# A change to a kernel

A Trainium2 kernel in raw Bass. Each change is traced through the code before it is run; then its result is given, and at the end why.

## The kernel

This version passes the check below. Parts that the changes do not touch are left out, as marked.

~~~python
from contextlib import ExitStack, contextmanager
import concourse.bass as bass
from concourse import mybir
ALU = mybir.AluOpType
ACT = mybir.ActivationFunctionType
F32 = mybir.dt.float32
I32 = mybir.dt.int32
U32 = mybir.dt.uint32
AX = mybir.AxisListType.X
P = 128
D = 256
KT = D // P
LN_EPS = 1e-5
# ... lines 14 to 19 stand in the diff
LO = 1 << LO_BITS
DROPPED = 4095
NOBODY = 8191
FLOOR = -1e30
START = -1e25
class Core:
    pass
class Stage:
    def __init__(self, nc, name):
        self.nc, self.name = nc, name
        self.stack = ExitStack()
        self.sems = []
    def sb(self, name, shape, dt=F32):
        return self.stack.enter_context(self.nc.sbuf_tensor(f"{self.name}_{name}", shape, dt))
    def sem(self, name):
        s = self.nc.alloc_semaphore(f"{self.name}_{name}")
        self.sems.append(s)
        return s
@contextmanager
def stage(nc, name):
    st = Stage(nc, name)
    yield st
    st.stack.close()
    nc.clear_and_free_semaphores(st.sems)
    nc.all_engine_barrier()
class Chain:
    def __init__(self, eng, sem):
        self.eng, self.sem, self.n = eng, sem, 0
    def __call__(self, ins):
        self.n += 1
        ins.then_inc(self.sem, 1)
        self.eng.wait_ge(self.sem, self.n)
    def add(self, ins):
        self.n += 1
        ins.then_inc(self.sem, 1)
# ... lines 55 to 59 left out
def when(eng, c, sem, value):
    eng.wait_ge(sem, value)
    eng.sem_inc(c.passed, 1)
def build_edge_table(nc, c, name, dst, src, weight, edges, half, table, base_row):
    NT = c.NT
    F = -(-edges // P)
    whole = edges // F
    rest = edges - whole * F
# ... lines 68 to 70 left out
    rows = table.shape[0]
    sorted_lo = nc.dram_tensor(f"{name}_sorted_lo", (1 + P * F, 2), I32, kind="Internal").ap()
    with stage(nc, name) as st:
        sb, sem = st.sb, st.sem
        dst_i, src_i = sb("dst_i", [P, F], I32), sb("src_i", [P, F], I32)
        pay = sb("pay", [P, F, 2], I32)
        prev = sb("prev", [P, F, 2], I32)
        digit, other = sb("digit", [P, F]), sb("other", [P, F])
        eq, run, pos, keep = sb("eq", [P, F]), sb("run", [P, F]), sb("pos", [P, F]), sb("keep", [P, F])
        pos_i = sb("pos_i", [P, F], I32)
        tmp_i = sb("tmp_i", [P, F], I32)
        pay_s, pos_s = sb("pay_s", [P, 2, half, 2], I32), sb("pos_s", [P, 2, half], I32)
# ... lines 83 to 86 left out
        peak = sb("peak", [LO, 2])
        before_i, before_f = sb("before_i", [P, 1], I32), sb("before_f", [P, 1])
        ordered, step, apart, descents = (sb(n, [P, 1]) for n in ("ordered", "step", "apart", "descents"))
        turns_f, turns_i = sb("turns_f", [1, 4]), sb("turns_i", [1, 4], I32)
        row, row2, row3 = sb("row", [1, LO]), sb("row2", [1, LO]), sb("row3", [1, LO])
        row_i = sb("row_i", [1, LO], I32)
        bases = sb("bases", [P, NT + 1])
        empty = sb("empty", [P, AT_ONCE * SLOTS, 2], I32)
        zrow = sb("zrow", [1, 2], I32)
        loaded, chain_sem, stored, counted = (sem(n) for n in ("loaded", "chain", "stored", "counted"))
# ... lines 97 to 99 left out
        ps = c.psum
        with nc.Block() as block:
            @block.sync
            def _(sp):
                def rows_of(tile, ap):
                    sp.wait_ge(cleared, 2)
                    sp.dma_start(tile[0:whole, :], ap[0:whole * F].rearrange("(p f) -> p f", f=F)).then_inc(loaded, 16)
                    if rest:
                        sp.dma_start(tile[whole:whole + 1, 0:rest],
                                     ap[whole * F:edges].rearrange("(a f) -> a f", a=1)).then_inc(loaded, 16)
                rows_of(dst_i, dst)
                rows_of(src_i, src)
                rows_of(tmp_i, weight)
                held = min(whole, P - 1)
                sp.dma_start(before_i[1:1 + held, :],
                             dst[0:held * F].rearrange("(p f) -> p f", f=F)[:, F - 1:F], allow_slow_non_contiguous=True).then_inc(loaded, 16)
                sp.dma_start(sorted_lo[0:1, :], zrow[:, :]).then_inc(stored, 16)
                def relay(second, n):
                    for a in range(2):
                        sp.sem_inc(free[second][a], 1)
                    with sp.Fori(0, n) as i:
                        for a in range(2):
                            when(sp, c, sent[second][a], (i + 1) * (16 * half))
                            sp.sem_inc(free[second][a], 1)
                sp.wait_ge(packed, 1)
                sp.dma_start(sorted_lo[1:1 + P * F, :].rearrange("(p f) w -> p f w", f=F), pay[:, :, :]).then_inc(stored, 16)
                sp.wait_ge(stored, 32)
                sp.wait_ge(known, 1)
                relay(0, sp.value_load(turns_i[0:1, 2:3], min_val=1, max_val=turns))
# ... lines 129 to 139 stand in the diff
            def _(dve):
                ch = Chain(dve, chain_sem)
                dve.memset(dst_i[:, :], DROPPED).then_inc(cleared, 1)
                dve.memset(src_i[:, :], 0)
                dve.memset(zrow[:, :], 0)
                dve.memset(before_i[:, :], 0)
                dve.memset(cnt[:, :], 0.0)
                dve.memset(empty[:, :, :], NOBODY)
                dve.memset(pos[:, :], 0.0)
                ch(dve.memset(tmp_i[:, :], 0))
                dve.sem_inc(cleared, 1)
                dve.wait_ge(loaded, (112 if rest else 64))
                ch(dve.tensor_scalar(other[:, :], src_i[:, :], float(c.N - 1), None, ALU.min))
                ch(dve.tensor_scalar(digit[:, :], dst_i[:, :], float(DROPPED), float(1 << NODE_BITS), ALU.min, ALU.mult))
                ch(dve.tensor_tensor(other[:, :], digit[:, :], other[:, :], ALU.add))
                ch.add(dve.tensor_copy(pay[:, :, 0], other[:, :]))
                ch.add(dve.tensor_copy(pay[:, :, 1], tmp_i[:, :]))
                ch(dve.tensor_scalar(digit[:, :], dst_i[:, :], float(DROPPED), None, ALU.min))
                dve.sem_inc(packed, 1)
                ch(dve.tensor_scalar(before_f[:, :], before_i[:, :], float(DROPPED), None, ALU.min))
                ch.add(dve.tensor_tensor(eq[:, 0:1], before_f[:, :], digit[:, 0:1], ALU.is_gt))
                ch(dve.tensor_tensor(eq[:, 1:F], digit[:, 0:F - 1], digit[:, 1:F], ALU.is_gt))
                ch(dve.tensor_reduce(descents[:, :], eq[:, :], AX, ALU.max))
# ... lines 163 to 167 left out
                for k, n in enumerate((LO, HI, turns)):
# ... lines 169 to 172 left out
                n_lo = dve.value_load(turns_i[0:1, 0:1], min_val=1, max_val=LO)
                n_hi = dve.value_load(turns_i[0:1, 1:2], min_val=1, max_val=HI)
                n_turns = dve.value_load(turns_i[0:1, 2:3], min_val=1, max_val=turns)
# ... lines 176 to 179 left out
                with dve.Fori(0, n_lo) as b:
                    ch.restart()
                    ch(dve.tensor_scalar(eq[:, :], digit[:, :], c.iota[:, bass.ds(b, 1)], None, ALU.is_equal))
                    ch(dve.tensor_reduce(cnt[:, bass.ds(b, 1)], eq[:, :], AX, ALU.add))
# ... lines 184 to 190 left out
                def positions(n):
                    with dve.Fori(0, n) as b:
# ... lines 193 to 195 left out
                        ch.add(dve.copy_predicated(pos[:, :], eq[:, :].bitcast(I32), run[:, :]))
                        ch.join()
                    ch.restart()
                def stage_out(second, n):
                    with dve.Fori(0, n) as i:
# ... lines 201 to 232 left out
                ch(dve.tensor_reduce(cum[:, 0:1], keep[:, :], AX, ALU.min))
                ch(dve.tensor_copy(allsame[:, :], cum[:, 0:1].broadcast_to([P, LO])))
                with dve.Fori(0, n_hi) as b:
# ... lines 236 to 254 left out
                with dve.Fori(0, NT) as b:
                    ch.restart()
                    ch(dve.scalar_tensor_tensor(run[:, :], digit[:, :], c.iota[:, bass.ds(b, 1)], pos[:, :], ALU.is_equal, ALU.mult))
                    ch(dve.tensor_reduce(cnt[:, bass.ds(b, 1)], run[:, :], AX, ALU.max))
# ... lines 259 to 262 left out
                ch(dve.tensor_reduce(peak[:, 0:1], peak_t[:, :], AX, ALU.max))
# ... lines 264 to 273 left out
                ch(dve.tensor_copy(base_row[:, 0:NT + 1], row3[:, 0:NT + 1]))
# ... lines 275 to 287 left out
                ch(dve.tensor_scalar(run[:, :], digit[:, :], float(NT), float(rows), ALU.is_ge, ALU.mult))
                ch(dve.tensor_tensor(pos[:, :], pos[:, :], run[:, :], ALU.add))
                with dve.Fori(0, NT) as b:
# ... lines 291 to 299 left out
            def _(pe):
# ... lines 301 to 303 left out
                pe.matmul(ps[:, 0, 0:LO], c.before[:, :], cnt[:, :], start=True, stop=True)
                pe.matmul(ps[:, 1, 0:LO], c.ones[:, :], cnt[:, :], start=True, stop=True).then_inc(mm, 1)
                pe.wait_ge(counted, 2)
                pe.transpose(ps[0:LO, 0, 0:P], last[:, :], c.ident[:, :])
                pe.transpose(ps[0:LO, 1, 0:P], allsame[:, :], c.ident[:, :]).then_inc(mm, 1)
                pe.wait_ge(counted, 3)
                pe.transpose(ps[:, 2, 0:LO], carry_t[:, :], c.ident[0:LO, 0:LO]).then_inc(mm, 1)
                pe.wait_ge(counted, 4)
                pe.transpose(ps[0:LO, 3, 0:P], cnt[:, :], c.ident[:, :]).then_inc(mm, 1)
                pe.wait_ge(counted, 5)
                pe.transpose(ps[0:1, 4, 0:LO], peak[:, 0:1], c.ident[0:LO, 0:LO]).then_inc(mm, 1)
# ... lines 315 to 317 left out
            def _(pool):
                pool.wait_ge(known, 1)
                n_turns = pool.value_load(turns_i[0:1, 2:3], min_val=1, max_val=turns)
                for second in range(2):
                    if second:
                        pool.wait_ge(emptied, 1)
                    with pool.Fori(0, turns if second else n_turns) as i:
                        for a in range(2):
                            when(pool, c, staged[second][a], i + 1)
                            for k in range(half):
                                pool.indirect_dma_start(
# ... lines 329 to 331 left out
                                    bounds_check=rows - 1 if second else P * F, oob_is_err=False).then_inc(sent[second][a], 16)
# ... lines 333 to 350 left out
def prepare(nc, c, name, src, weights, width, norm=True, bias=None, attend=None, transposed=False,
            hidden=None, rows=None, xn_rows=False, scores=None, neighbours=None, keep_xt=False, add=False, ready=None, add_xn=False):
    NB = c.NT // U
    H = attend[0] if attend else 0
    N = width + 2 * H
    row_width = (width + H) if not xn_rows else 2 * D
    with stage(nc, name) as st:
        sb, sem = st.sb, st.sem
        w = ready if ready is not None else sb("w", [P, KT, N])
        stats, moments, rstd = sb("stats", [P, U, 6]), sb("moments", [P, U, 2]), sb("rstd", [P, U])
        xn, xt = sb("xn", [P, U, D]), sb("xt", [P, U, D])
        out_rows = sb("rows", [P, U, row_width]) if rows is not None else None
# ... lines 363 to 368 left out
        if hidden:
            w1 = sb("w1", [P, KT, P])
            b1 = sb("b1", [P, 1])
            hid = sb("hid", [P, U, P])
        chain_sem, loaded, weighed, flipped_w = (sem(n) for n in ("chain", "loaded", "weighed", "flipped_w"))
# ... lines 374 to 382 left out
        stored = sem("stored")
        hidden_in, hidden_out = sem("hidden_in"), sem("hidden_out")
        varied, rooted = sem("varied"), sem("rooted")
        ps = c.psum
        loads = []
        if ready is None and not transposed:
# ... lines 389 to 401 left out
        if hidden:
            loads.append((w1[:, :, :], hidden[0].rearrange("(k p) n -> p k n", p=P)))
            loads.append((b1[:, :], hidden[1].rearrange("(p o) -> p o", o=1)))
        with nc.Block() as block:
            @block.sync
            def _(sp):
# ... lines 408 to 410 left out
                if rows is not None:
                    sp.sem_inc(stored, 1)
                    with sp.Fori(0, NB) as i:
# ... lines 414 to 416 left out
                        sp.dma_start(rows[bass.ds(i * (U * P), U * P), 0:row_width].rearrange("(j p) w -> p j w", p=P),
                                     out_rows[:, :, :]).then_inc(sent, 16)
                        when(sp, c, sent, (i + 1) * 16)
                        sp.sem_inc(stored, 1)
            @block.vector
            def _(dve):
# ... lines 423 to 426 left out
                if attend:
                    for a in range(2):
                        for k in range(KT):
                            ch(dve.tensor_tensor(prod[:, :], w[:, k, 0:width], vec[:, a, :], ALU.mult))
                            ch(dve.tensor_reduce(w[:, k, width + a * H:width + (a + 1) * H],
                                                 prod[:, :].rearrange("p (h d) -> p h d", h=H), AX, ALU.add))
# ... lines 433 to 437 left out
                dve.sem_inc(weighed, 1)
                ch.restart()
                with dve.Fori(0, NB) as i:
# ... lines 441 to 450 left out
                    if xn_rows:
                        when(dve, c, stored, i + 1)
                        ch(dve.tensor_copy(out_rows[:, :, D:2 * D], xn[:, :, :]))
                        dve.sem_inc(filled, 1)
                    for j in range(U):
                        t = i * U + j
                        when(dve, c, evacuated, t + U + 1) if rows is not None else when(dve, c, multiplied, t + 1)
                        if attend:
                            ch(dve.tensor_copy(c.er[:, bass.ds(t * 8, H)], ps[:, 3 + j, width + H:width + 2 * H]))
# ... lines 460 to 468 left out
            def _(pe):
                pe.sem_inc(flipped, 1)
                if transposed:
                    pe.wait_ge(loaded, 16 * len(loads))
                    for a in range(2):
                        for k in range(KT):
                            for n in range(KT):
                                ins = pe.transpose(ps[:, 2 * a + k, n * P:(n + 1) * P], raw[:, a, n, k * P:(k + 1) * P], c.ident[:, :])
                        ins.then_inc(flipped_w, 1)
                pe.wait_ge(weighed, 1)
                with pe.Fori(0, NB) as i:
                    when(pe, c, normed, i + 1)
                    when(pe, c, turned, i + 1)
                    for j in range(U):
                        for k in range(KT):
                            ins = pe.transpose(ps[:, j // 2, (j % 2) * D + k * P:(j % 2) * D + (k + 1) * P],
                                               xn[:, j, k * P:(k + 1) * P], c.ident[:, :])
                    ins.then_inc(flipped, 1)
                    when(pe, c, turned, i + 2)
                    if hidden:
                        for j in range(U):
                            when(pe, c, taken, i * U + j + 1)
                            for k in range(KT):
                                ins = pe.matmul(ps[:, 3 + j, 0:P], w1[:, k, :], xt[:, j, k * P:(k + 1) * P],
                                                start=(k == 0), stop=(k == KT - 1))
                            ins.then_inc(hidden_in, 1)
                    for j in range(U):
# ... lines 496 to 499 left out
                        else:
                            when(pe, c, taken, t + 1)
                            if rows is not None:
                                when(pe, c, evacuated, t + 1)
                            for k in range(KT):
                                ins = pe.matmul(ps[:, 3 + j, 0:N], xt[:, j, k * P:(k + 1) * P], w[:, k, 0:N],
                                                start=(k == 0), stop=(k == KT - 1 and bias is None))
                        if bias is not None:
                            ins = pe.matmul(ps[:, 3 + j, 0:N], c.ones[0:1, :], bias_row[:, :], start=False, stop=True)
                        ins.then_inc(multiplied, 1)
            @block.scalar
            def _(act):
                act.sem_inc(turned, 1)
                if rows is not None:
                    act.sem_inc(evacuated, U)
                with act.Fori(0, NB) as i:
# ... lines 516 to 521 left out
                    for q in range(3):
                        n = min(2, U - 2 * q)
                        ins = act.activation(xt[:, 2 * q:2 * q + n, :].rearrange("p u d -> p (u d)"), ps[:, q, 0:n * D], ACT.Copy)
                    ins.then_inc(turned, 1)
                    if hidden:
                        for j in range(U):
                            when(act, c, hidden_in, i * U + j + 1)
                            act.activation(hid[:, j, :], ps[:, 3 + j, 0:P], ACT.Relu, bias=b1[:, :]).then_inc(hidden_out, 1)
                    if rows is not None:
                        when(act, c, stored, i + 1)
                        for j in range(U):
                            when(act, c, multiplied, i * U + j + 1)
                            n = D if xn_rows else width + H
                            act.activation(out_rows[:, j, 0:n], ps[:, 3 + j, 0:n], ACT.Copy).then_inc(evacuated, 1)
            @block.gpsimd
            def _(pool):
                if keep_xt:
                    pool.sem_inc(kept, 1)
                    with pool.Fori(0, NB) as i:
                        when(pool, c, turned, i + 2)
                        pool.tensor_copy(c.xt[:, bass.ds(i * (U * D), U * D)], xt[:, :, :].rearrange("p u d -> p (u d)")).then_inc(kept, 1)
def attend_edges(nc, c, name, table, base_row, rows, H, DH, loops=False, tiny=0.0, bias=None, relu=False,
                 out=None, add=False, neighbours=None, fallback=False):
    VW = H * DH
    by_feature = neighbours is not None
    SC = 0 if by_feature else VW
    V0 = D if by_feature else 0
    RW = VW + H
# ... lines 550 to 575 stand in the diff
        valued, summed = sem("valued"), sem("summed")
        reset = sem("reset")
        need_self = loops or fallback
        ps = c.psum
        def tiles(eng, body, before=None, after=None):
            with eng.Fori(0, c.NT) as t:
                if before:
                    before(t)
                b0 = eng.value_load(base_row[0:1, bass.ds(t, 1)], min_val=0, max_val=blocks - 2)
                b1 = eng.value_load(base_row[0:1, bass.ds(t + 1, 1)], min_val=1, max_val=blocks - 1)
                with eng.Fori(b0, b1) as b:
                    body(t, b)
# ... lines 588 to 594 stand in the diff
        with nc.Block() as block:
            @block.sync
# ... lines 597 to 624 stand in the diff
                                out=got[:, at:at + RW], out_offset=None, in_=rows[:, :],
                                in_offset=bass.IndirectOffsetOnAxis(ap=idx[:, a, k, 0:1].bitcast(U32), axis=0),
# ... lines 627 to 637 stand in the diff
                    if by_feature:
                        scores = buffer(b, 0, D)
                        act.activation(scores, scores, ACT.Copy, bias=FLOOR, scale=0.0).then_inc(reset, 1)
                tiles(act, exponentials, before=load_self if need_self else None)
            if by_feature:
# ... lines 643 to 682 stand in the diff
                        ch.add(dve.memset(later[:, :], 0.0))
                    ch.join()
                def by_heads(t, b):
                    ch.restart()
                    when(dve, c, arrived, b + 1)
                    er = c.er[:, bass.ds(t * 8, H)].unsqueeze(1).broadcast_to([P, SLOTS, H])
                    ch(dve.tensor_tensor(e[:, 0:SLOTS, :], buffer(b, SC, SC + H), er, ALU.add))
                    ch(dve.scalar_tensor_tensor(e[:, 0:SLOTS, :], e[:, 0:SLOTS, :], SLOPE, e[:, 0:SLOTS, :], ALU.mult, ALU.max))
                    ch(dve.tensor_reduce(top[:, :], e[:, :, :].rearrange("p s h -> p h s"), AX, ALU.max))
                    ch(dve.tensor_tensor(d[:, :, :], e[:, :, :], top[:, :].unsqueeze(1).broadcast_to([P, SLOTS + 1, H]), ALU.subtract))
                    dve.sem_inc(shifted, 1)
                    ch.add(dve.tensor_copy(e[:, SLOTS, :], top[:, :]))
                    ch.add(dve.tensor_scalar(buffer(b, SC, SC + H), d[:, 0:SLOTS, :], 0.0, FLOOR, ALU.mult, ALU.add))
                    ch.join()
                    when(dve, c, weighed, b + 1)
                    ch.add(dve.tensor_tensor(
                        v[:, :, :].rearrange("p s (h d) -> p s h d", h=H),
                        buffer(b, V0, V0 + VW).rearrange("p s (h d) -> p s h d", h=H),
                        p[:, 0:SLOTS, :].unsqueeze(3).broadcast_to([P, SLOTS, H, DH]), ALU.mult))
                    ch.add(dve.tensor_tensor(by_head(acc), by_head(acc), spread(p[:, SLOTS, :]), ALU.mult))
                    ch.join()
                    dve.sem_inc(freed, 1)
                    ch.add(dve.tensor_tensor(p[:, SLOTS, :], p[:, SLOTS, :], den, ALU.mult))
                    ch.add(dve.tensor_reduce(part[:, :], v[:, :, :].rearrange("p s w -> p w s"), AX, ALU.add))
                    ch.join()
                    ch.add(dve.tensor_reduce(den, p[:, :, :].rearrange("p s h -> p h s"), AX, ALU.add))
                    ch.add(dve.tensor_tensor(acc, acc, part[:, :], ALU.add))
                    ch.join()
                def rescale(b_next):
                    two = both[:, :].rearrange("p (two d) -> p two d", two=2)
                    ch(dve.tensor_tensor(two, two, weights_of(b_next + 1)[:, SLOTS, 0, :].unsqueeze(1).broadcast_to([P, 2, D]), ALU.mult))
                def add_sums(b_next):
                    when(dve, c, summed, b_next + 1)
                    bank = ps[:, :, :].rearrange("p b n -> p (b n)")[:, bass.ds(((b_next + 1) % 2) * 512, 512)]
# ... lines 717 to 726 stand in the diff
                    ch.join()
                    ch.add(dve.tensor_tensor(d[:, 0:SLOTS, :], buffer(b, 0, D), part[:, :].unsqueeze(1).broadcast_to([P, SLOTS, D]), ALU.subtract))
                    ch.add(dve.tensor_copy(top[:, :], new[:, :]))
# ... lines 730 to 735 stand in the diff
                    ch.join()
                    dve.sem_inc(valued, 1)
                    dve.sem_inc(freed, 1)
                    add_sums(b)
                    ch(dve.memset(later[:, :], 1.0))
# ... lines 741 to 752 stand in the diff
                    else:
                        if tiny:
                            ch(dve.tensor_scalar(den, den, tiny, None, ALU.add))
                        ch(dve.reciprocal(rden[:, :], den))
                        ch(dve.tensor_tensor(by_head(acc), by_head(acc), spread(rden[:, :]), ALU.mult))
                    if need_self:
                        dve.sem_inc(self_free, 1)
                    if bias is not None:
                        ch(dve.tensor_tensor(acc, acc, bias_all[:, :], ALU.add))
                    if relu:
                        ch(dve.tensor_scalar(acc, acc, 0.0, None, ALU.max))
                    target = out[:, bass.ds(t * VW, VW)]
                    if add:
                        ch(dve.tensor_tensor(target, target, acc, ALU.add))
                    else:
                        ch(dve.tensor_copy(target, acc))
                tiles(dve, by_features if by_feature else by_heads, before=begin, after=finish)
                ch.restart()
def set_weights(nc, c, name, edge_table, base_row, wmat):
    blocks = edge_table.shape[0] // (P * SLOTS)
    with stage(nc, name) as st:
        sb, sem = st.sb, st.sem
        blk = sb("blk", [P, SLOTS, 2], I32)
# ... lines 776 to 778 left out
        chain_sem, loaded, freed, filled, flipped = (sem(n) for n in ("chain", "loaded", "freed", "filled", "flipped"))
        ps = c.psum
        with nc.Block() as block:
            @block.sync
            def _(sp):
                with sp.Fori(0, KT) as t:
                    b0 = sp.value_load(base_row[0:1, bass.ds(t, 1)], min_val=0, max_val=blocks - 1)
                    b1 = sp.value_load(base_row[0:1, bass.ds(t + 1, 1)], min_val=1, max_val=blocks)
                    with sp.Fori(b0, b1) as b:
                        when(sp, c, freed, b + 1)
# ... lines 789 to 791 left out
            def _(dve):
                ch = Chain(dve, chain_sem)
                dve.sem_inc(freed, 1)
                ch(dve.memset(wt[:, :, :], 0.0))
                ch.restart()
                for t in range(KT):
                    b0 = dve.value_load(base_row[0:1, t:t + 1], min_val=0, max_val=blocks - 1)
                    b1 = dve.value_load(base_row[0:1, t + 1:t + 2], min_val=1, max_val=blocks)
                    with dve.Fori(b0, b1) as b:
# ... lines 801 to 803 left out
                        for k in range(SLOTS):
                            ch(dve.tensor_scalar(mask[:, :], c.iota[:, 0:D], src[:, k:k + 1], None, ALU.is_equal))
                            ch(dve.copy_predicated(wt[:, t, :], mask[:, :].bitcast(I32), blk[:, k, 1:2].bitcast(F32).broadcast_to([P, D])))
                        dve.sem_inc(freed, 1)
# ... lines 808 to 813 left out
            def _(pe):
                pe.wait_ge(filled, 1)
                for k in range(KT):
                    for n in range(KT):
                        ins = pe.transpose(ps[:, k, n * P:(n + 1) * P], wt[:, n, k * P:(k + 1) * P], c.ident[:, :])
                ins.then_inc(flipped, 1)
def gate(nc, c, name, E, mode, agg=None, gamma=None, beta=None):
    NT = c.NT
    with stage(nc, name) as st:
        sb, sem = st.sb, st.sem
# ... lines 824 to 834 left out
        with nc.Block() as block:
# ... lines 836 to 841 left out
            def _(dve):
                ch = Chain(dve, chain_sem)
                if agg is not None:
# ... lines 845 to 847 left out
                    ch(dve.tensor_reduce(u[:, :], a3, AX, ALU.add))
# ... lines 849 to 851 left out
                    ch(dve.tensor_reduce(z[:, :], sq[:, :, :], AX, ALU.add))
# ... lines 853 to 861 left out
                    ch(dve.tensor_reduce(s[:, :, :], v4, AX, ALU.add))
# ... lines 863 to 865 left out
                if mode in ("softmax2", "normalised"):
                    ch(dve.tensor_reduce(m1[:, :], s[:, :, :], AX, ALU.max))
# ... lines 868 to 870 left out
                    ch(dve.tensor_reduce(u[:, :], t1[:, :, :], AX, ALU.add))
                    ch(dve.reciprocal(z[:, :], u[:, :]))
                    ch(dve.tensor_tensor(s[:, :, :], t1[:, :, :], sp3(z[:, :]), ALU.mult))
                def best(m, oh):
                    ch(dve.tensor_reduce(m[:, :], s[:, :, :], AX, ALU.max))
# ... lines 876 to 878 left out
                    ch(dve.tensor_reduce(i1[:, :], t1[:, :, :], AX, ALU.min))
# ... lines 880 to 904 left out
            def _(act):
# ... lines 906 to 910 left out
                if mode in ("softmax2", "normalised"):
                    n += 1
                    act.wait_ge(shifted, n)
                    act.activation(t1[:, :, :], t1[:, :, :], ACT.Exp).then_inc(exped, 1)
                if mode in ("softmax", "softmax2"):
                    n += 1
                    act.wait_ge(shifted, n)
                    act.activation(u[:, :], u[:, :], ACT.Exp).then_inc(exped, 1)
def experts(nc, c, name, E, func, layers):
# ... lines 920 to 923 left out
    NL = len(inner)
    sizes = [w.shape[2] // P for w, _ in inner]
    HT = sizes[-1]
    with stage(nc, name) as st:
        sb, sem = st.sb, st.sem
        w = [sb(f"w{l}", [P, 2, wl.shape[1] // P, wl.shape[2]]) for l, (wl, _) in enumerate(inner)]
# ... lines 930 to 939 left out
        ps = c.psum
# ... lines 941 to 944 left out
        with nc.Block() as block:
            @block.sync
            def _(sp):
                with nc.allow_non_contiguous_dma(reason="biases, one column per block"), sp.Fori(0, E // 2) as pair:
                    for a in range(2):
                        e = pair * 2 + a
                        when(sp, c, used, (e + 1) * (turns * HT))
                        for l, (wl, bl) in enumerate(inner):
# ... lines 953 to 958 left out
            def _(pe):
                pe.sem_inc(used, credits)
                with pe.Fori(0, E // 2) as pair:
                    for a in range(2):
                        e = pair * 2 + a
                        when(pe, c, loaded[a], (pair + 1) * (16 * n_loads))
                        with pe.Fori(0, turns) as i:
                            turn = e * turns + i
                            q = 0
                            def outputs(m):
# ... lines 969 to 976 left out
                                for j in range(C):
                                    ins = pe.matmul(ps[:, 4 + j // 2, (j % 2) * D:(j % 2 + 1) * D],
                                                    h[-1][:, m % 2, j * P:(j + 1) * P], wl_sb[:, a, m, :],
                                                    start=False, stop=(m == HT - 1), skip_group_check=True)
                                ins.then_inc(used, 1)
                            for l in range(NL):
                                for m in range(sizes[l]):
# ... lines 984 to 987 left out
                                    for y, (lo, hi) in enumerate(HALVES):
                                        for k in range(kn):
                                            rhs = (xt[:, bass.ds(i * C + lo, hi - lo), k, :] if l == 0
                                                   else h[l - 1][:, k, lo * P:hi * P])
                                            ins = pe.matmul(ps[:, 2 * (q % 2) + y, 0:(hi - lo) * P], w[l][:, a, k, m * P:(m + 1) * P],
                                                            rhs, start=(k == 0), stop=(k == kn - 1))
                                    ins.then_inc(product, 1)
# ... lines 995 to 999 left out
            def _(act):
                act.sem_inc(hidden, 2)
                with act.Fori(0, E // 2) as pair:
                    for a in range(2):
                        e = pair * 2 + a
                        with act.Fori(0, turns) as i:
                            turn = e * turns + i
                            q = 0
                            for l in range(NL):
                                for m in range(sizes[l]):
# ... lines 1010 to 1012 left out
                                    for y, (lo, hi) in enumerate(HALVES):
                                        ins = act.activation(h[l][:, m % 2 if l == NL - 1 else m, lo * P:hi * P],
                                                             ps[:, 2 * (q % 2) + y, 0:(hi - lo) * P], func,
                                                             bias=b[l][:, a, m:m + 1])
                                    ins.then_inc(hidden, 1)
                                    q += 1
            @block.vector
            def _(dve):
                ch = Chain(dve, chain_sem)
                dve.sem_inc(added, 1)
                with dve.Fori(0, E // 2) as pair:
                    for a in range(2):
                        e = pair * 2 + a
                        with dve.Fori(0, turns) as i:
                            ch.restart()
                            when(dve, c, used, (e * turns + i + 1) * HT + credits)
                            for j in range(C):
                                t = i * C + j
                                target = c.x[:, bass.ds(t * D, D)]
                                ch.add(dve.scalar_tensor_tensor(target, ps[:, 4 + j // 2, (j % 2) * D:(j % 2 + 1) * D],
                                                                c.g[:, bass.ds(t * 8 + e, 1)], target, ALU.mult, ALU.add))
                            ch.join()
                            dve.sem_inc(added, 1)
                ch.restart()
def gnn_transformer_kernel(nc, a, out):
    c = Core()
    c.N = a["x"].shape[0]
    c.NT = -(-c.N // P)
    NT = c.NT
# ... lines 1042 to 1048 stand in the diff
        c.x = sb("x", [P, NT * D])
        c.xt = sb("xt", [P, NT * D])
        c.er = sb("er", [P, NT * 8])
        c.lg = sb("lg", [P, NT * 8])
        c.g = sb("g", [P, NT * 8])
        agg = sb("agg", [P, NT * 16])
        wmat = sb("wmat", [P, KT, D])
        c.ident, c.before, c.ones = sb("ident", [P, P]), sb("before", [P, P]), sb("ones", [P, P])
        c.iota, iota_i = sb("iota", [P, D]), sb("iota_i", [P, D], I32)
        base_main, base_gate = sb("base_main", [1, NT + 1], I32), sb("base_gate", [1, NT + 1], I32)
        c.psum = ctx.enter_context(nc.psum_tensor("ps", [P, 8, 512], F32))
        c.passed = nc.alloc_semaphore("passed")
        E_main, E_gate = a["src"].shape[0], a["L1_ffn_edge_index"].shape[1]
        table_main = nc.dram_tensor("table_main", (blocks_of(E_main) * P * SLOTS, 2), I32, kind="Internal").ap()
        table_gate = nc.dram_tensor("table_gate", (blocks_of(E_gate) * P * SLOTS, 2), I32, kind="Internal").ap()
        with stage(nc, "begin") as st:
            loaded, counted, cleared, filled = (st.sem(n) for n in ("loaded", "counted", "cleared", "filled"))
            with nc.Block() as block:
                @block.sync
                def _(sp):
                    sp.dma_start(c.x[:, 0:(NT - 1) * D].rearrange("p (t d) -> p t d", d=D),
                                 a["x"][0:(NT - 1) * P, :].rearrange("(t p) d -> p t d", p=P)).then_inc(loaded, 16)
                    sp.wait_ge(cleared, 1)
# ... lines 1072 to 1081 left out
                def _(pool):
                    pool.iota(iota_i[:, :], pattern=[[1, D]], base=0, channel_multiplier=0).then_inc(counted, 1)
                    pool.memset(c.ident[:, :], 0.0).then_inc(filled, 1)
                    pool.memset(c.before[:, :], 1.0).then_inc(filled, 1)
                    pool.wait_ge(filled, 2)
                    pool.affine_select(out=c.ident[:, :], in_=c.ident[:, :], compare_op=ALU.not_equal, fill=1.0,
                                       base=0, pattern=[[-1, P]], channel_multiplier=1)
                    pool.affine_select(out=c.before[:, :], in_=c.before[:, :], compare_op=ALU.is_gt, fill=0.0,
                                       base=0, pattern=[[1, P]], channel_multiplier=-1)
        build_edge_table(nc, c, "main", a["dst"], a["src"], a["edge_weight"].bitcast(I32), E_main, 17, table_main, base_main)
# ... lines 1092 to 1094 left out
        for l in range(2):
            rows = rows_of(D + 1)
            prepare(nc, c, f"l0p{l}", c.xt if l else c.x, by_block(a["L0_gnn_W"][l]), D, norm=(l == 0),
                    attend=(1, a["L0_gnn_attn_l"][l], a["L0_gnn_attn_r"][l]), rows=rows)
            attend_edges(nc, c, f"l0a{l}", table_main, base_main, rows, 1, D, loops=True, bias=a["L0_gnn_bias"][l],
# ... lines 1100 to 1104 left out
        prepare(nc, c, "l1p", c.x, None, D, ready=wmat, add=True)
        rows = rows_of(16 + 4)
        flat = lambda v: v.rearrange("h d -> (h d)")
        prepare(nc, c, "l1f", c.x, by_block(a["L1_ffn_W_gat"]), 16,
                attend=(4, flat(a["L1_ffn_att_src"]), flat(a["L1_ffn_att_dst"])), rows=rows, keep_xt=True)
        attend_edges(nc, c, "l1a", table_gate, base_gate, rows, 4, 4, loops=True, tiny=1e-16, bias=a["L1_ffn_b_gat"], out=agg)
        gate(nc, c, "l1g", 4, "softmax", agg=agg, gamma=a["L1_ffn_ln_gamma"], beta=a["L1_ffn_ln_beta"])
        experts(nc, c, "l1e", 4, ACT.Gelu, [(a["L1_ffn_W1"], a["L1_ffn_b1"]), (a["L1_ffn_W2"], a["L1_ffn_b2"])])
        rows = rows_of(2 * D)
        prepare(nc, c, "l2p", c.x, (a["L2_gnn_W_self"], a["L2_gnn_W_nb"]), 2 * D, transposed=True,
                bias=[(0, a["L2_gnn_b_self"]), (D, a["L2_gnn_b_nb"])], rows=rows, xn_rows=True, neighbours=c.xt)
        attend_edges(nc, c, "l2a", table_main, base_main, rows, D, 1, neighbours=c.xt, fallback=True, out=c.x, add=True)
# ... lines 1117 to 1122 left out
        rows = rows_of(D + 8)
        prepare(nc, c, "l3p", c.x, a["L3_gnn_W"].rearrange("(k p) h d -> p k (h d)", p=P), D,
                attend=(8, flat(a["L3_gnn_att_src"]), flat(a["L3_gnn_att_dst"])), rows=rows)
        attend_edges(nc, c, "l3a", table_main, base_main, rows, 8, D // 8, tiny=1e-16, bias=a["L3_gnn_bias"], relu=True,
# ... lines 1127 to 1131 left out
        with stage(nc, "end") as st:
            stored = st.sem("stored")
            with nc.Block() as block:
                @block.sync
                def _(sp):
                    sp.dma_start(out[0:(NT - 1) * P, :].rearrange("(t p) d -> p t d", p=P),
                                 c.x[:, 0:(NT - 1) * D].rearrange("p (t d) -> p t d", d=D)).then_inc(stored, 16)
                    sp.dma_start(out[(NT - 1) * P:c.N, :], c.x[0:tail, (NT - 1) * D:NT * D]).then_inc(stored, 16)
                    sp.wait_ge(stored, 32)
# ... lines 1141 to 1155 left out
~~~

## The check

Each version is built for the chip and then run in the instruction-level simulator with its race detector on. The run must end, and the outputs must be finite and agree with the reference within bounds. A version can fail by a data race, a semaphore race, a deadlock, NaN or inf, wrong values, a read of memory that it has not written, or a refusal by the build. The simulator fills memory that was never written with NaN and refuses most reads of bytes that still belong to an earlier tile.

## Change 1, to the kernel above

~~~diff
--- before.py
+++ after.py
@@ -14,6 +14,7 @@
 SLOPE = 0.2
 U = 5
 SLOTS = 8
+BUFFERS = 4
 AT_ONCE = 8
 NODE_BITS = 12
 LO_BITS = 6
@@ -129,11 +130,11 @@
                 sp.dma_start(pay[:, :, :], sorted_lo[1:1 + P * F, :].rearrange("(p f) w -> p f w", f=F)).then_inc(reloaded, 16)
                 sp.dma_start(prev[:, :, :], sorted_lo[0:P * F, :].rearrange("(p f) w -> p f w", f=F)).then_inc(reloaded, 16)
                 sp.wait_ge(based, 1)
-                n = sp.value_load(base_row[0:1, NT:NT + 1], min_val=1, max_val=rows // (P * SLOTS) - (4 + AT_ONCE))
-                with sp.Fori(0, (n + (2 + AT_ONCE)) // AT_ONCE) as b:
+                n = sp.value_load(base_row[0:1, NT:NT + 1], min_val=1, max_val=rows // (P * SLOTS) - (2 * BUFFERS + AT_ONCE))
+                with sp.Fori(0, (n + (2 * BUFFERS - 1 + AT_ONCE)) // AT_ONCE) as b:
                     sp.dma_start(table[bass.ds(b * (AT_ONCE * P * SLOTS), AT_ONCE * P * SLOTS), :].rearrange(
                         "(p s) w -> p s w", s=AT_ONCE * SLOTS), empty[:, :, :]).then_inc(stored, 16)
-                sp.wait_ge(stored, (n + (2 + AT_ONCE)) // AT_ONCE * 16 + 32)
+                sp.wait_ge(stored, (n + (2 * BUFFERS - 1 + AT_ONCE)) // AT_ONCE * 16 + 32)
                 sp.sem_inc(emptied, 1)
                 relay(1, turns)
             @block.vector
@@ -550,26 +551,27 @@
     blocks = table.shape[0] // (P * SLOTS)
     with stage(nc, name) as st:
         sb, sem = st.sb, st.sem
-        idx = sb("idx", [P, 2, SLOTS, 2], I32)
-        got = sb("got", [P, 2 * SLOTS * RW])
-        self_row = sb("self_row", [P, RW])
+        idx = sb("idx", [P, BUFFERS, SLOTS, 2], I32)
+        got = sb("got", [P, BUFFERS * SLOTS * RW])
+        self_rows = sb("self_rows", [P, 2 * RW]) if loops or fallback else None
         e = sb("e", [P, SLOTS + 1, H]) if not by_feature else None
         d = sb("d", [P, SLOTS + 1, H])
         p = sb("p", [P, SLOTS + 1, H]) if not by_feature else None
         v = sb("v", [P, SLOTS, VW]) if not by_feature else None
         PV = (SLOTS + 1) * 2 * D
         pv = sb("pv", [P, 2 * PV]) if by_feature else None
-        zeros = sb("zeros", [P, 2 * D]) if by_feature else None
+        warmed, warm = sb("warmed", [P, 1]), sem("warm")
         later = sb("later", [P, 1])
         top, new, rden = sb("top", [P, H]), sb("new", [P, H]), sb("rden", [P, H])
         both = sb("both", [P, H + VW])
         den, acc = both[:, 0:H], both[:, H:H + VW]
         part = sb("part", [P, VW])
+        peak = sb("peak", [P, H]) if by_feature else None
         bias_all = sb("bias", [P, VW]) if bias is not None else None
         chain_sem, loaded = sem("chain"), sem("loaded")
         self_in, self_free = sem("self_in"), sem("self_free")
-        idx_in = [sem("idx_in_a"), sem("idx_in_b")]
-        gathered = [sem("got_a"), sem("got_b")]
+        idx_in = [sem(f"idx_in_{a}") for a in range(BUFFERS)]
+        gathered = [sem(f"got_{a}") for a in range(BUFFERS)]
         arrived = sem("arrived")
         freed = sem("freed")
         shifted, weighed = sem("shifted"), sem("weighed")
@@ -588,7 +590,7 @@
                 if after:
                     after(t, b1)
         def buffer(b, lo, hi):
-            rows_b = got[:, bass.ds((b % 2) * (SLOTS * RW), SLOTS * RW)].rearrange("p (s w) -> p s w", w=RW)
+            rows_b = got[:, bass.ds((b % BUFFERS) * (SLOTS * RW), SLOTS * RW)].rearrange("p (s w) -> p s w", w=RW)
             return rows_b[:, :, lo:hi]
         def weights_of(b):
             return pv[:, bass.ds((b % 2) * PV, PV)].rearrange("p (s two d) -> p s two d", two=2, d=D)
@@ -597,28 +599,28 @@
             def _(sp):
                 if bias is not None:
                     sp.dma_start(bias_all[:, :], bias.rearrange("(o n) -> o n", o=1).broadcast_to([P, VW])).then_inc(loaded, 16)
-                total = sp.value_load(base_row[0:1, c.NT:c.NT + 1], min_val=1, max_val=blocks - 4)
+                total = sp.value_load(base_row[0:1, c.NT:c.NT + 1], min_val=1, max_val=blocks - 2 * BUFFERS)
                 def load(b, a):
                     sp.dma_start(idx[:, a, :, :], table[bass.ds(b * (P * SLOTS), P * SLOTS), :].rearrange(
                         "(p s) w -> p s w", s=SLOTS)).then_inc(idx_in[a], 16)
-                for a in range(2):
+                for a in range(BUFFERS):
                     load(a, a)
-                with sp.Fori(0, (total + 1) // 2) as q:
-                    for a in range(2):
+                with sp.Fori(0, (total + BUFFERS) // BUFFERS) as q:
+                    for a in range(BUFFERS):
                         when(sp, c, gathered[a], (q + 1) * (16 * SLOTS))
                         sp.sem_inc(arrived, 1)
-                        load(q * 2 + (2 + a), a)
-                for a in range(2):
-                    when(sp, c, idx_in[a], ((total + 1) // 2 + 1) * 16)
+                        load(q * BUFFERS + (BUFFERS + a), a)
+                for a in range(BUFFERS):
+                    when(sp, c, idx_in[a], ((total + BUFFERS) // BUFFERS + 1) * 16)
             @block.gpsimd
             def _(pool):
-                total = pool.value_load(base_row[0:1, c.NT:c.NT + 1], min_val=1, max_val=blocks - 4)
-                with pool.Fori(0, (total + 1) // 2) as q:
-                    for a in range(2):
+                total = pool.value_load(base_row[0:1, c.NT:c.NT + 1], min_val=1, max_val=blocks - 2 * BUFFERS)
+                with pool.Fori(0, (total + BUFFERS) // BUFFERS) as q:
+                    for a in range(BUFFERS):
                         when(pool, c, idx_in[a], (q + 1) * 16)
-                        when(pool, c, freed, q * 2 + (a + 1))
+                        when(pool, c, freed, q * BUFFERS + (a + 1))
                         if by_feature:
-                            when(pool, c, reset, q * 2 + (a + 1))
+                            when(pool, c, reset, q * BUFFERS + (a + 1))
                         for k in range(SLOTS):
                             at = (a * SLOTS + k) * RW
                             pool.indirect_dma_start(
@@ -627,11 +629,13 @@
                                 bounds_check=c.N - 1, oob_is_err=False).then_inc(gathered[a], 16)
             @block.scalar
             def _(act):
+                act.wait_ge(warm, 1)
+                act.activation(warmed[:, :], warmed[:, :], ACT.Exp)
                 if by_feature:
-                    act.sem_inc(reset, 2)
+                    act.sem_inc(reset, BUFFERS)
                 def load_self(t):
                     when(act, c, self_free, t + 1)
-                    act.dma_start(self_row[:, :], rows[bass.ds(t * P, P), 0:RW]).then_inc(self_in, 16)
+                    act.dma_start(self_rows[:, bass.ds((t % 2) * RW, RW)], rows[bass.ds(t * P, P), 0:RW]).then_inc(self_in, 16)
                 def exponentials(t, b):
                     when(act, c, shifted, b + 1)
                     act.activation(weights_of(b)[:, :, 0, :] if by_feature else p[:, :, :], d[:, :, :], ACT.Exp).then_inc(weighed, 1)
@@ -643,40 +647,48 @@
                 @block.tensor
                 def _(pe):
                     pe.wait_ge(loaded, 1)
-                    pe.matmul(ps[:, 1, :], c.ident[:, :], zeros[:, :], start=True, stop=True).then_inc(summed, 1)
+                    pe.matmul(ps[:, 1, :], c.ident[:, :], pv[:, 0:2 * D], start=True, stop=True).then_inc(summed, 1)
                     def sums(t, b):
-                        when(pe, c, valued, b + 1)
-                        bank = (b % 2) * 512
-                        for k in range(SLOTS):
-                            ins = pe.matmul(ps[:, :, :].rearrange("p b n -> p (b n)")[:, bass.ds(bank, 512)], c.ident[:, :],
-                                            pv[:, bass.ds((b % 2) * PV + k * (2 * D), 2 * D)],
-                                            start=(k == 0), stop=(k == SLOTS - 1))
+                        for part_of, ready in enumerate((weighed, valued)):
+                            when(pe, c, ready, b + 1)
+                            bank = (b % 2) * 512 + part_of * D
+                            for k in range(SLOTS):
+                                ins = pe.matmul(ps[:, :, :].rearrange("p b n -> p (b n)")[:, bass.ds(bank, D)], c.ident[:, :],
+                                                pv[:, bass.ds((b % 2) * PV + (k * (2 * D) + part_of * D), D)],
+                                                start=(k == 0), stop=(k == SLOTS - 1))
                         ins.then_inc(summed, 1)
                     tiles(pe, sums)
             @block.vector
             def _(dve):
                 ch = Chain(dve, chain_sem)
+                dve.memset(warmed[:, :], 0.0).then_inc(warm, 1)
                 ch(dve.memset(got[:, :], FLOOR))
                 if by_feature:
-                    ch(dve.memset(zeros[:, :], 0.0))
                     ch(dve.memset(pv[:, :], 0.0))
                     dve.sem_inc(loaded, 1)
-                dve.sem_inc(self_free, 1)
-                dve.sem_inc(freed, 2)
+                dve.sem_inc(self_free, 2)
+                dve.sem_inc(freed, BUFFERS)
                 if bias is not None:
                     dve.wait_ge(loaded, 16)
                 ch.restart()
                 by_head = lambda ap: ap.rearrange("p (h d) -> p h d", h=H)
                 spread = lambda ap: ap.unsqueeze(2).broadcast_to([P, H, DH])
+                own = lambda t, lo, hi: self_rows[:, bass.ds((t % 2) * RW + lo, hi - lo)]
+                def largest(b):
+                    when(dve, c, arrived, b + 1)
+                    ch(dve.tensor_reduce(peak[:, :], buffer(b, 0, D).rearrange("p s w -> p w s"), AX, ALU.max))
+                if by_feature:
+                    dve.wait_ge(arrived, 1)
+                    ch(dve.tensor_reduce(peak[:, :], got[:, 0:SLOTS * RW].rearrange("p (s w) -> p w s", w=RW)[:, 0:D, :], AX, ALU.max))
                 def begin(t):
                     ch.restart()
-                    if need_self:
+                    if loops:
                         when(dve, c, self_in, (t + 1) * 16)
                     if loops:
-                        ch(dve.tensor_tensor(top[:, :], self_row[:, SC:SC + H], c.er[:, bass.ds(t * 8, H)], ALU.add))
+                        ch(dve.tensor_tensor(top[:, :], own(t, SC, SC + H), c.er[:, bass.ds(t * 8, H)], ALU.add))
                         ch.add(dve.scalar_tensor_tensor(e[:, SLOTS, :], top[:, :], SLOPE, top[:, :], ALU.mult, ALU.max))
                         ch.add(dve.memset(den, 1.0))
-                        ch.add(dve.tensor_copy(acc, self_row[:, 0:VW]))
+                        ch.add(dve.tensor_copy(acc, own(t, 0, VW)))
                     else:
                         ch.add(dve.memset(top[:, :] if by_feature else e[:, SLOTS, :], START))
                         ch.add(dve.memset(both[:, :], 0.0))
@@ -717,10 +729,8 @@
                     ch(dve.scalar_tensor_tensor(both[:, :], bank, later[:, :], both[:, :], ALU.mult, ALU.add))
                 def by_features(t, b):
                     ch.restart()
-                    when(dve, c, arrived, b + 1)
                     near = neighbours[:, bass.ds(t * D, D)]
-                    ch(dve.tensor_reduce(new[:, :], buffer(b, 0, D).rearrange("p s w -> p w s"), AX, ALU.max))
-                    ch(dve.tensor_tensor(new[:, :], new[:, :], near, ALU.add))
+                    ch(dve.tensor_tensor(new[:, :], peak[:, :], near, ALU.add))
                     ch(dve.tensor_tensor(new[:, :], new[:, :], top[:, :], ALU.max))
                     ch.add(dve.tensor_tensor(d[:, SLOTS, :], top[:, :], new[:, :], ALU.subtract))
                     ch.add(dve.tensor_tensor(part[:, :], new[:, :], near, ALU.subtract))
@@ -730,6 +740,7 @@
                     ch.join()
                     dve.sem_inc(shifted, 1)
                     rescale(b)
+                    largest(b + 1)
                     when(dve, c, weighed, b + 1)
                     w_b = weights_of(b)
                     ch.add(dve.tensor_tensor(w_b[:, 0:SLOTS, 1, :], buffer(b, D, 2 * D), w_b[:, 0:SLOTS, 0, :], ALU.mult))
@@ -741,12 +752,13 @@
                 def finish(t, b1):
                     ch.restart()
                     if by_feature:
+                        when(dve, c, self_in, (t + 1) * 16)
                         rescale(b1)
                         add_sums(b1)
                     if fallback:
                         ch(dve.tensor_scalar(top[:, :], den, 0.0, None, ALU.is_equal))
                         ch(dve.tensor_tensor(den, den, top[:, :], ALU.add))
-                        ch(dve.tensor_tensor(part[:, :], top[:, :], self_row[:, V0:V0 + VW], ALU.mult))
+                        ch(dve.tensor_tensor(part[:, :], top[:, :], own(t, V0, V0 + VW), ALU.mult))
                         ch(dve.reciprocal(rden[:, :], den))
                         ch(dve.tensor_tensor(acc, acc, rden[:, :], ALU.mult))
                         ch(dve.tensor_tensor(acc, acc, part[:, :], ALU.add))
@@ -1042,7 +1054,7 @@
     tail = c.N - (NT - 1) * P
     rows_of = lambda w: nc.dram_tensor(f"rows_{w}_{nc.next_id()}", (NT * P, w), F32, kind="Internal").ap()
     def blocks_of(edges):
-        return -(-edges // SLOTS) + NT + 4 + AT_ONCE
+        return -(-edges // SLOTS) + NT + 2 * BUFFERS + AT_ONCE
     with ExitStack() as ctx:
         def sb(name, shape, dt=F32):
             return ctx.enter_context(nc.sbuf_tensor(name, shape, dt))
~~~

### Trace

1. Hunks in order.
 - `BUFFERS = 4` is new.
 - The `empty` fill in `build_edge_table` covers more table blocks, with new bounds on `n`.
 - `idx` and `got` grow to 4 slots. `self_row` becomes a two-slot `self_rows`. `zeros` goes. `warmed`, `warm` and `peak` arrive. `idx_in` and `gathered` get one semaphore per slot.
 - `buffer` indexes `b % BUFFERS`. The sync and gpsimd loops make `(total + 4) // 4` trips.
 - Scalar adds a warm-up Exp and starts `reset` at 4. `load_self` alternates slots on the single `self_in`.
 - The tensor engine takes its first zeros from `pv[:, 0:2 * D]` and splits `sums` into a `weighed` half and a `valued` half.
 - Vector starts `self_free` at 2 and `freed` at 4, and adds `largest`. For `by_feature` the `self_in` wait moves from `begin` to `finish`.
 - `blocks_of` grows.

2. Table bounds. The fill covers floor((n+15)/8)*8 blocks, which is at least n+8 and at most n+15. With n at most blocks-16, the top stays within the table. Index loads reach block 4*trips+3, with trips = (total+4)//4, so at most total+7, which is inside the filled n+8. With total=3 there is 1 trip, 4 gathers and loads up to block 7. With total=5 there are 2 trips and loads up to 11, against n+7=12. The bounds hold.

3. Counts over the gather ring. Block B waits `freed` B+1, and `freed` is 4 plus the blocks done. B=4 needs 5, so block 0 is done. The last gathered block is at most total+3 and needs total+4, which is the final value; `reset` matches. `largest(b + 1)` on the last block waits `arrived` total+1, and 4*trips is at least total+1. No hang here. Final `idx_in[a]` is (trips+1)*16, as waited for.

4. `peak`. The first reduction waits `arrived` 1. Block b consumes `peak` in a chained add before `largest(b + 1)` overwrites it. Could scalar's reset of the scores hit a pending `peak` read? It writes `buffer(b)` after `shifted` b+1, while `largest(b)` ran one block earlier, or in the prologue for b=0. That is ordered by the `shifted` increment.

5. Warm-up. `dve.memset(warmed[:, :], 0.0).then_inc(warm, 1)` precedes `act.wait_ge(warm, 1)`, so the Exp reads written bytes.

6. PSUM in the split `sums`. Bank b%2 is written in columns 0..255 after `weighed` b+1, then 256..511 after `valued` b+1. The second `start` clears the bits of the whole bank; the Trainium skill's PSUM page states that only bits go, not data, and the first group has finished by then. Does the earlier start meet a vector read? Bank b%2 was last read by `add_sums(b - 1)`, chained before `shifted` b+1, which precedes `weighed` b+1. `add_sums(b)` reads the other bank. After a tile's end, `finish` reads bank (b1+1)%2 and the next block writes b1%2. No collision.

7. Reuse of `pv`. Scalar writes block b+1 into buffer (b+1)%2 after `shifted` b+2. Vector has by then passed `add_sums(b)`, which waits `summed` b+1: the initial matmul plus sums 0..b-1. On the tensor engine block b-1 was the last to read that buffer, so in the steady state these reads are ordered.

8. First trip of `pv`. The initial matmul is `pe.matmul(ps[:, 1, :], c.ident[:, :], pv[:, 0:2 * D], ...)`. Columns 0..511 are buffer 0, slot 0, both halves. Scalar's first exponential is `act.activation(weights_of(b)[:, :, 0, :] ...)` with b=0, which writes buffer 0 slots 0..8, half 0: columns 0..255 among them. What puts the matmul's read before that write? Tensor waits `loaded` 1 and runs. Scalar waits `warm`, `self_free` and `shifted` 1.

9. Before `shifted` 1, vector waits `arrived` 1, then runs `begin(0)` and the first half of `by_features`. `arrived` comes from sync after `gathered[0]`. Those gathers wait `idx_in`, `freed` and `reset`. None of these is incremented by the tensor engine. Apart from `c.passed`, its only increment is `summed`, first waited for in `add_sums(0)`, which stands after `shifted` and after `when(dve, c, weighed, b + 1)`. The vector's product into `w_b[:, 0:SLOTS, 1, :]` overwrites columns 256..511 before that wait as well.

10. Could `c.passed` order them? `when` only increments it, and no printed line waits on it. `summed` 1 would order writes to buffer 1 (step 7), but the zeros come from buffer 0. The old `zeros` tile had no later writer, so the lost separation opens this hole. In practice the gathers make the write late, yet nothing enforces it. The engines are independent and ordered only by semaphores, as the Trainium skill's overview says. This is an unordered read and write of `pv[:, 0:512]` in stage `l2a`.

11. `self_in` with two slots. By heads, `begin(t)` waits for 16*(t+1) before that tile's `shifted`, so a tile with a block keeps the next load behind the wait. By features, `finish(0)` waits for 16, while scalar may issue `load_self(1)` straight after the last exponential of tile 0, since `self_free` starts at 2. Both DMAs raise `self_in`, and nothing has waited for the first. The Trainium skill's DMA page warns that two DMAs in flight on one semaphore can meet a wait with mixed increments. A second fault: a semaphore race, reached at the end of the first tile of `l2a`.

12. Slot reuse in `self_rows`: `load_self(2)` waits `self_free` 3, given after tile 0's last read. That is sound.

13. Space. `got` becomes 4*8*512*4 = 65536 bytes per partition in `l2a`, up 32 KiB. NT is not printed, so no total can be formed.

14. Weighing. Two unordered places stand, both in the by-feature stage. The `pv` overlap comes at its first block, before the `self_in` wait of its first `finish`. Likely values would still be right, so the failure would come from the race detector: a data race between the tensor engine's initial read of `pv` and the first writes to it. A semaphore race is the next candidate.

Verdict before the run: it fails with a data race (chance of passing: 14 in 100).

### Result

The version failed with a data race.

~~~text
RaceCondition: Single-core race (core 0)
WRITE(l2a_pv) without proper synchronization with prior op READ(l2a_pv) which is PE instruction #3021, but this WRITE is only synchronized with PE instructions through #3020.
Prior Instruction I-7210 :  PE Matmult wait:S[l2a_loaded]>=1 out=[dt.float32@ps_set+512:[[4096, 128], [1, 512]]] in=[dt.float32@l2a_pv_set:[[9216, 128], [1, 512]], dt.float32@ident_set:[[128, 128], [1, 128]]] start_tensor_calc=True stop_tensor_calc=True tile_size=(128, 128) tile_position=(0, 0)  update:S[l2a_summed]++1
Current Instruction I-7193 : ACT Activation out=[dt.float32@l2a_pv_set:R[Activation_tmp_7191][[9216, 128], [512, 9], [1, 256]]] in=[dt.float32@l2a_d_set:[[2304, 128], [1, 2304]], 0, 1, 0] func=ActivationFunctionType.Exp  update:S[l2a_weighed]++1
~~~

## Trying a fix

Steps 8 to 10 found it: the PE Matmult reading `l2a_pv` for `l2a_summed` is #3021; the `ACT` Exp write is synchronized only through #3020. Buffer 1 is zero too, and its writers follow `summed` 1. Step 11's `self_in` race is mended by waiting for earlier loads.

~~~diff
--- before.py
+++ after.py
@@ -636,4 +636,5 @@
                 def load_self(t):
                     when(act, c, self_free, t + 1)
+                    when(act, c, self_in, t * 16)
                     act.dma_start(self_rows[:, bass.ds((t % 2) * RW, RW)], rows[bass.ds(t * P, P), 0:RW]).then_inc(self_in, 16)
                 def exponentials(t, b):
@@ -648,5 +649,5 @@
                 def _(pe):
                     pe.wait_ge(loaded, 1)
-                    pe.matmul(ps[:, 1, :], c.ident[:, :], pv[:, 0:2 * D], start=True, stop=True).then_inc(summed, 1)
+                    pe.matmul(ps[:, 1, :], c.ident[:, :], pv[:, PV:PV + 2 * D], start=True, stop=True).then_inc(summed, 1)
                     def sums(t, b):
                         for part_of, ready in enumerate((weighed, valued)):
~~~

Block 1's Exp follows `shifted` 2, which vector gives after `add_sums(0)` has waited for `summed` 1, so the zero read comes first. Each self load now follows all earlier `self_in` increments; the first wait is for 0, and no load depends on a later one. No space is added. The remaining risk is a hidden fault in the split PSUM groups or interleaved `pv` halves. Chance of passing: 80 in 100.

The patched version passed the check.

The run confirms a passing version, though not on a chip. Reading buffer 1 cures the overlap: the wait for `summed` 1 now stands before its first writers. The `self_in` wait was not tested alone, and no run had reported its race. It keeps the two slots but gives up overlap between successive self loads. Vector's `self_in` wait could instead move back from `finish` to `begin` where every tile has a block.

## Why change 1 failed

The rule is the checker's: a write must be synchronized with an earlier read of the same bytes. Before the change the matmul read `zeros`, a tile of its own that no later printed line writes, so the missing wait did no harm.

On a chip the order is equally missing, but the code discards that bank: the first `add_sums` multiplies it by `later`, which `begin` set to 0.0. Finite stray weights therefore change nothing; only the checker objects (not run).

The trace in hindsight. The forecast of a data race was right. Steps 8 and 9 decided it, and they hold. The result settles the doubt in step 10, whether anything unseen orders the pair. The vector's product in step 9 is likely a second unordered write, which the message does not name. The `self_in` fault of step 11 was not reported in the failing run. The patched version does not have it, because scalar waits for t * 16 before it issues `load_self(t)`. Step 13 could form no space total; the passing run shows that the tiles fit.

To carry over. When a dedicated constant tile is replaced by part of a working buffer, find the first writer of exactly those columns and the wait that puts the old reader before it; here buffer 1 had such a wait through `summed` and buffer 0 had none.
